# A change to a kernel

A Trainium2 kernel in Tile for eight cores. Each change is traced through the code before it is run; then its result is given, and at the end why.

## The inputs

From the reference program:

~~~python
kernel_name = 'mk_recurrent_d2_jaxref_r8_71ac75'
~~~

The reference program's inputs, by name, type and shape, before any split over the cores:

~~~text
L0_attn_x: bfloat16 [4, 1024, 128]
L0_attn_W_in: bfloat16 [128, 512]
L0_attn_conv_w: bfloat16 [256, 4]
L0_attn_conv_b: bfloat16 [256]
L0_attn_W_x: bfloat16 [256, 96]
L0_attn_W_dt: bfloat16 [64, 256]
L0_attn_b_dt: bfloat16 [256]
L0_attn_A_log: bfloat16 [256, 16]
L0_attn_D_param: bfloat16 [256]
L0_attn_W_out: bfloat16 [256, 128]
L0_ffn_gate_w: bfloat16 [8, 128]
L0_ffn_w1: bfloat16 [8, 128, 352]
L0_ffn_w2: bfloat16 [8, 352, 128]
L0_ffn_w3: bfloat16 [8, 128, 352]
L0_ffn_sw1: bfloat16 [128, 192]
L0_ffn_sw2: bfloat16 [192, 128]
L0_ffn_sw3: bfloat16 [128, 192]
L1_attn_queries: bfloat16 [4, 32, 128]
L1_attn_combiners: bfloat16 [4, 128, 32]
L1_ffn_gate_w: bfloat16 [8, 128]
L1_ffn_w_gate: bfloat16 [8, 128, 176]
L1_ffn_w_up: bfloat16 [8, 128, 176]
L1_ffn_w_down: bfloat16 [8, 176, 128]
L1_ffn_sw_gate: bfloat16 [128, 176]
L1_ffn_sw_up: bfloat16 [128, 176]
L1_ffn_sw_down: bfloat16 [176, 128]
L1_ffn_shared_gate_w: bfloat16 [1, 128]
~~~

## The kernel

This version passes the check below. Lines that stand in the diff are not repeated here, as marked.

~~~python
# ... lines 1 to 3 stand in the diff
from concourse.replica_groups import get_hbm_peer
ACT = mybir.ActivationFunctionType
ALU = mybir.AluOpType
AX = mybir.AxisListType
ET = mybir.EngineType
BF = mybir.dt.bfloat16
F16 = mybir.dt.float16
F32 = mybir.dt.float32
G8 = [list(range(8))]
NT0 = 24
NT1 = 13
LN_EXP = "natural_log_exp_and_others"
def input_shard_spec():
    return {
        "L0_attn_x": (("core_a", "core_b"), None, None),
        "L0_attn_W_dt": (None, "hbm"),
        "L0_attn_b_dt": ("hbm",),
        "L0_attn_A_log": ("hbm", None),
        "L0_attn_D_param": ("hbm",),
    }
def _consts():
    p = np.arange(128)
    ident = np.eye(128)
# ... lines 27 to 33 stand in the diff
    id_d = nc.inline_tensor(id_np, name="const_id")
    cb_d = nc.inline_tensor(cb_np, name="const_bf")
    V, S, P, T, Q = nc.vector, nc.scalar, nc.gpsimd, nc.tensor, nc.sync
    I = ins
    with (
# ... lines 39 to 46 stand in the diff
            return lambda name, dt=F32: ps.tile([128, 512], dt, name=name, tag=tag, bufs=bufs)
        mm, hp = bank("mm", 1), bank("h", 5)
        S.preload_act_table_set(LN_EXP)
        pid = nc.partition_id()
        h = nc.snap(pid % 2)
        yrecv = [W([128, 256], F16, f"yrecv{c}") for c in range(2)]
        grecv = W([128, 128], F16, "grecv")
        every = [W([128, 8, 256], BF, f"every{c}") for c in range(2)]
        shared = [yrecv[0][:], yrecv[1][:], grecv[:], every[0][:], every[1][:]]
# ... lines 56 to 62 stand in the diff
        rows = W([48, 128], BF, "rows")
        wx = W([128, 2, 96], BF, "wx")
        wdt = W([64, 128], BF, "wdt")
        wout = W([128, 2, 128], BF, "wout")
        w1 = W([128, 8, 352], BF, "w1")
        w3 = W([128, 8, 352], BF, "w3")
        w2 = W([128, 22, 128], BF, "w2")
        sw1 = W([128, 192], BF, "sw1")
        sw3 = W([128, 192], BF, "sw3")
        sw2 = W([128, 2, 128], BF, "sw2")
        qs = W([128, 128], BF, "qs")
        cs = W([128, 4, 32], BF, "cs")
        v1 = W([128, 8, 176], BF, "v1")
        v3 = W([128, 8, 176], BF, "v3")
        v2 = W([128, 11, 128], BF, "v2")
        sv1 = W([128, 176], BF, "sv1")
        sv3 = W([128, 176], BF, "sv3")
        sv2 = W([128, 2, 128], BF, "sv2")
        def ld(eng, dst, src):
            eng.dma_start(out=dst, in_=src)
        ld(Q, x[:, 0:2], xd[:, 0:2])
        ld(S, win[:].rearrange("p a b -> p (a b)"), I["L0_attn_W_in"][:, :])
# ... lines 85 to 139 stand in the diff
                    V.bn_aggr(mv[:, b, i, :], st[:, 2 * b + i, :])
# ... lines 141 to 200 stand in the diff
            e, t1, l = sp("e"), sp("t1"), sp("l")
            S.activation(e[:], pd[:], ACT.Exp, bias=bdtf)
            V.tensor_scalar(t1[:], e[:], 22026.0, 1.0, ALU.min, ALU.add)
            S.activation(l[:], t1[:], ACT.Ln)
# ... lines 205 to 215 stand in the diff
                if c == 0:
                    V.tensor_copy(dst[:, cc_], pb[:])
                else:
                    S.activation(dst[:, cc_], pb[:], ACT.Copy)
        urep, dA, hs, dbs, py = {}, {}, {}, {}, {}
        def decay(c, g):
            cc_ = slice(c * 512, (c + 1) * 512)
            if c == 0 and g < 3:
                ur = hp(f"pu{g}")
                T.matmul(ur[:], rep[:, 128 * g:128 * g + 128], u[:, cc_], start=True, stop=True)
            else:
                ur = r.tile([128, 512], BF, name=f"ur{c}_{g}", tag="ur", bufs=8)
                Q.dma_start(out=ur[:], in_=u[8 * g:8 * g + 8, cc_].unsqueeze(1).broadcast_to([8, 16, 512]))
            urep[c, g] = ur
            pr = hp(f"pr{c}_{g}")
            T.matmul(pr[:], rep[:, 128 * g:128 * g + 128], dt[:, cc_], start=True, stop=True)
            da = r.tile([128, 512], F32, name=f"da{c}_{g}", tag="da", bufs=16)
            S.activation(da[:], pr[:], ACT.Exp, scale=Aneg[:, g:g + 1])
            dA[c, g] = da
        def dbx(c, g):
            cc_ = slice(c * 512, (c + 1) * 512)
            db = r.tile([128, 512], BF, name=f"db{c}_{g}", tag="db", bufs=6)
            (V if c == 0 and g < 3 else P).tensor_tensor(db[:], urep[c, g][:], brep[:, cc_], ALU.mult)
            dbs[c, g] = db
        def scan(c, g):
            cc_ = slice(c * 512, (c + 1) * 512)
            if g == 0:
                py[c] = ps.tile([128, 512], F32, name=f"py{c}", tag="y", bufs=1)
                T.matmul(py[c][:], diagD[:], xc[:, bass.ds(h, 1), cc_].squeeze(1), start=True, stop=False)
            hh = r.tile([128, 512], BF, name=f"hh{c}_{g}", tag="hh", bufs=19)
# ... lines 246 to 252 stand in the diff
            flat = src[:].rearrange("p e i -> p (e i)")
            for j in range(n):
                lo, hi = j * 128, j * 128 + 128
                e0, e1 = lo // width, (hi - 1) // width
                if e0 == e1:
                    res.append([(flat[:, lo:hi], e0)])
                    continue
                b = e1 * width - lo
                ta = W([128, 2, 128], BF, f"{pre}{j}")
                P.memset(ta[:], 0.0)
                P.tensor_copy(ta[:, 0, 0:b], flat[:, lo:lo + b])
                P.tensor_copy(ta[:, 1, b:128], flat[:, lo + b:hi])
                res.append([(ta[:, 0, :], e0), (ta[:, 1, :], e1)])
            return res
# ... lines 267 to 335 stand in the diff
            def moe0(j):
                m = 128 if j < 23 else 64
                p1, p3 = hp(f"m1_{j}"), hp(f"m3_{j}")
                if j < 22:
                    g_l, ups, dn = w1f[:, j * 128:j * 128 + 128], up0[j], w2[:, j, :]
                else:
                    s0 = (j - 22) * 128
                    g_l, ups, dn = sw1[:, s0:s0 + m], [(sw3[:, s0:s0 + m], None)], sw2[0:m, j - 22, :]
                T.matmul(p1[0:m, :], g_l, xnOf, start=True, stop=True)
                for i, (wt, e) in enumerate(ups):
                    T.matmul(p3[0:m, :], wt, xnOf if e is None else xe[:, e, :], start=i == 0, stop=i == len(ups) - 1)
# ... lines 347 to 353 stand in the diff
                else:
                    V.tensor_tensor(ac[0:m, :], sl[0:m, :], p3[0:m, :], ALU.mult)
                T.matmul(acc0[:], dn, ac[0:m, :], start=j == 0, stop=j == NT0 - 1)
            nj = 0
            for g in range(16):
                if g >= 3:
                    dbx(0, g)
                scan(0, g)
                while nj < min(NT0, (g - 1) * 2 if g > 2 else g):
                    moe0(nj)
                    nj += 1
            zs = W([128, 1024], F16, "zs")
            for c in range(2):
                pz = mm(f"pz{c}")
                T.matmul(pz[:], win[:, bass.ds(h + 2, 1), :].squeeze(1), xnT[:, 4 + c * 512:4 + (c + 1) * 512], start=True, stop=True)
                S.activation(zs[:, c * 512:(c + 1) * 512], pz[:], ACT.Silu)
            g0T = W([128, 512], F32, "g0T")
            S.activation(g0T[:], acc0[:], ACT.Silu)
            yg = [W([128, 512], F16, f"yg{c}") for c in range(2)]
            def gate_send(c):
                V.tensor_tensor(yg[c][:], py[c][:], zs[:, c * 512:(c + 1) * 512], ALU.mult)
                for arm in tc.SwitchCoreId([ET.Pool], n=128):
                    pr = get_hbm_peer(arm.pa)
                    o = 256 * (1 - arm.logical % 2)
                    cc.remote_dma(yrecv[c][:], yg[c][:, o:o + 256], remote_sem=cc.sems[c],
                                  pid=pr.peer_pid, routing_id=pr.peer_routing_id, dma_engine_mask=pr.peer_dma_mask)
                cc.wait_inc(cc.sems[c], 16, acquire=[yrecv[c][:]])
            S.preload_act_table_set(LN_EXP)
            for g in range(6):
                decay(1, g)
                dbx(1, g)
            gate_send(0)
# ... lines 386 to 392 stand in the diff
                T.transpose(pg0[:, k * 128:(k + 1) * 128], g0T[:, k * 128:(k + 1) * 128], identf[:])
            V.tensor_copy(g0[:].rearrange("p a b -> p (a b)"), pg0[:])
            pqT = mm("pqT", BF)
            T.transpose(pqT[:, 0:128], qs[:], ident[:])
            qT = W([128, 128], BF, "qT")
            V.tensor_copy(qT[:], pqT[:, 0:128])
            xtb = W([128, 4, 128], F16, "xtb")
            x1 = W([128, 4, 128], F32, "x1")
            xnb, g1 = [None, None], [None, None]
            def layer1(c):
                bk = mm if c == 0 else hp
                ks = slice(2 * c, 2 * c + 2)
                psT = bk(f"psT{c}")
                own = yg[c][:].rearrange("p (b q i) -> p b i q", b=2, i=2)[:, bass.ds(h, 1)].squeeze(1)
                oth = yrecv[c][:].rearrange("p (q i) -> p i q", i=2)
                for i in range(2):
                    T.matmul(psT[:, i * 128:(i + 1) * 128], own[:, i, :], wout[:, bass.ds(h, 1), :].squeeze(1), start=True, stop=False)
                    T.matmul(psT[:, i * 128:(i + 1) * 128], oth[:, i, :], wout[:, bass.ds(1 - h, 1), :].squeeze(1), start=False, stop=True)
                V.tensor_tensor(x1[:, ks, :], psT[:, 0:256].rearrange("p (a b) -> p a b", b=128), g0[:, ks, :], ALU.mult)
                V.tensor_tensor(x1[:, ks, :], x1[:, ks, :], x[:, bass.ds(h + 2 * c, 1), :, :].squeeze(1), ALU.add)
                pxT = bk(f"pxT{c}")
                for i in range(2):
                    T.transpose(pxT[:, i * 128:(i + 1) * 128], x1[:, 2 * c + i, :], identf[:])
                x1T = W([128, 256], F32, f"x1T{c}")
                s1_ = W([128, 2, 6], F32, f"st1{c}")
                m1 = W([128, 2, 2], F32, f"mv1{c}")
                for i in range(2):
                    V.bn_stats(s1_[:, i, :], x1[:, 2 * c + i, :])
                    V.bn_aggr(m1[:, i, :], s1_[:, i, :])
                rs = W([128, 2], F32, f"rs{c}")
                S.activation(rs[:], m1[:, :, 1], ACT.Ln, bias=eps[:])
                S.activation(rs[:], rs[:], ACT.Exp, scale=-0.5)
                S.activation(x1T[:], pxT[:, 0:256], ACT.Copy)
                ptk = bk(f"ptk{c}", F16)
                for i in range(2):
                    V.tensor_scalar(xtb[:, 2 * c + i, :], x1[:, 2 * c + i, :], m1[:, i, 0:1], rs[:, i:i + 1], ALU.subtract, ALU.mult)
                    T.transpose(ptk[:, i * 128:(i + 1) * 128], xtb[:, 2 * c + i, :], identh[:])
                xb = W([128, 256], F16, f"xb{c}")
                V.tensor_copy(xb[:], ptk[:, 0:256])
# ... lines 432 to 451 stand in the diff
                V.tensor_copy(cT1[:], pc1[0:9, 0:256])
# ... lines 453 to 464 stand in the diff
                    acc1[c] = ps.tile([128, 512], F32, name=f"acc1{c}", tag="acc", bufs=1)
                acc = acc1[c]
                n = min(2, NT1 - j0)
                p1, p3 = hp(f"n1_{c}{j0}"), hp(f"n3_{c}{j0}")
                m = 128
                dns = []
                for k in range(n):
                    j = j0 + k
                    m = 128 if j < 12 else 48
                    if j < 11:
                        g_l, ups, dn = v1f[:, j * 128:j * 128 + 128], up1[j], v2[:, j, :]
                    else:
                        s0 = (j - 11) * 128
                        g_l, ups, dn = sv1[:, s0:s0 + m], [(sv3[:, s0:s0 + m], 8)], sv2[0:m, j - 11, :]
                    dns.append(dn)
                    ks = slice(k * 256, (k + 1) * 256)
                    T.matmul(p1[0:m, ks], g_l, xb[:], start=True, stop=True)
                    for i, (wt, e) in enumerate(ups):
                        T.matmul(p3[0:m, ks], wt, xe1[:, e, :], start=i == 0, stop=i == len(ups) - 1)
                f = n * 256
# ... lines 485 to 493 stand in the diff
                pgt = mm(f"pgt{c}", F16)
                for i in range(2):
                    T.transpose(pgt[:, i * 128:(i + 1) * 128], gt[:, i * 128:(i + 1) * 128], identh[:])
                g1[c] = pgt
# ... lines 498 to 520 stand in the diff
            gm = W([128, 128], F16, "gm")
            V.scalar_tensor_tensor(gm[:], pg[:, 0:128], 1.0 / 64, bmask, ALU.mult, ALU.mult)
            for arm in tc.SwitchCoreId([ET.Pool], n=128):
# ... lines 524 to 531 stand in the diff
            T.matmul(pP[:, 0:128], grecv[:], csf, start=False, stop=True)
            P1 = W([128, 128], F16, "P1")
            V.tensor_copy(P1[:], pP[:, 0:128])
            pM = mm("pM")
            T.matmul(pM[:, 0:128], qT[:], P1[:], start=True, stop=True)
            MB = W([128, 128], F16, "MB")
            V.scalar_tensor_tensor(MB[:], pM[:, 0:128], 64.0, bmask, ALU.mult, ALU.mult)
            pS = mm("pS")
            for k in range(4):
                c, i = k // 2, k % 2
                T.matmul(pS[:, k * 128:(k + 1) * 128], xnb[c][:, i * 128:(i + 1) * 128], MB[:], start=True, stop=True)
            s1 = W([128, 4, 128], F32, "s1")
# ... lines 544 to 557 stand in the diff
~~~

## The check

Each version is built for the chip and then run in the instruction-level simulator with its race detector on. The run must end, and the outputs must be finite and agree with the reference within bounds. A version can fail by a data race, a semaphore race, a deadlock, NaN or inf, wrong values, a read of memory that it has not written, or a refusal by the build. The simulator fills memory that was never written with NaN and refuses most reads of bytes that still belong to an earlier tile. Tile gives a tile its slot at its first write; tiles of one tag take their slots in the order in which the code first writes them, while other ready work may be reordered; a deadlock over slots is found when the kernel is built.

## Change 1, to the kernel above

~~~diff
--- before.py
+++ after.py
@@ -1,3 +1,4 @@
+import contextlib
 import ml_dtypes
 import numpy as np
 from concourse import bass, mybir
@@ -27,7 +28,8 @@
     ysel = np.zeros((128, 248))
     ysel[p, 120 + p // 16] = 1.0
     bmask = (p[:, None] // 32 == p[None, :] // 32).astype(np.float64)
-    return [a.astype(ml_dtypes.bfloat16) for a in (ident, np.concatenate([ysel, bmask], 1))]
+    rmask = np.stack([p >= 176 * e % 128 for e in range(1, 8)], 1).astype(np.float64)
+    return [a.astype(ml_dtypes.bfloat16) for a in (ident, np.concatenate([ysel, bmask, rmask], 1))]
 def kernel(tc, ins, outs):
     nc = tc.nc
     id_np, cb_np = _consts()
@@ -39,8 +41,12 @@
         tc.sbuf_pool(name="w", bufs=1) as w,
         tc.sbuf_pool(name="r", bufs=3) as r,
         tc.psum_pool(name="ps", bufs=1) as ps,
-        tc.manual_schedule(engines={ET.Activation, ET.SP}),
+        contextlib.ExitStack() as order,
     ):
+        def schedule(*engines):
+            order.close()
+            order.enter_context(tc.manual_schedule(engines=set(engines)))
+        schedule(ET.Activation, ET.SP, ET.PE, ET.DVE)
         def W(shape, dt, name):
             return w.tile(shape, dt, name=name)
         def bank(tag, bufs):
@@ -56,7 +62,7 @@
         x = W([128, 4, 2, 128], BF, "x")
         xd = I["L0_attn_x"][0].rearrange("(b p i) d -> p b i d", p=128, i=2)
         ident = W([128, 128], BF, "ident")
-        cb = W([128, 376], BF, "cb")
+        cb = W([128, 383], BF, "cb")
         rep = W([128, 2048], BF, "rep")
         win = W([128, 4, 128], BF, "win")
         cwb = W([128, 2, 128, 4], BF, "cwb")
@@ -85,55 +91,65 @@
         ld(Q, ident[:], id_d[:, :])
         ld(S, cwb[:].rearrange("p a b c -> p (a b c)"), I["L0_attn_conv_w"].rearrange("d k -> (d k)").unsqueeze(0).broadcast_to([128, 1024]))
         ld(Q, x[:, 2:4], xd[:, 2:4])
-        ld(P, rows[16:18, :], I["L0_attn_conv_b"].rearrange("(k d) -> k d", k=2))
+        ld(S, rows[16:18, :], I["L0_attn_conv_b"].rearrange("(k d) -> k d", k=2))
+        ld(Q, wx[:], I["L0_attn_W_x"].rearrange("(k p) c -> p k c", p=128))
+        ld(Q, wdt[:], I["L0_attn_W_dt"][:, :])
         ld(P, rows[0:16, :], I["L0_attn_A_log"].rearrange("(g a) n -> g (a n)", g=16))
         ld(P, rows[18:19, :], I["L0_attn_b_dt"][:].unsqueeze(0))
         ld(P, rows[19:20, :], I["L0_attn_D_param"][:].unsqueeze(0))
         ld(P, rows[20:28, :], I["L0_ffn_gate_w"][:, :])
         ld(P, rows[28:36, :], I["L1_ffn_gate_w"][:, :])
         ld(P, rows[36:37, :], I["L1_ffn_shared_gate_w"][:, :])
-        ld(Q, wx[:], I["L0_attn_W_x"].rearrange("(k p) c -> p k c", p=128))
-        ld(Q, wdt[:], I["L0_attn_W_dt"][:, :])
-        ld(Q, w3[:], I["L0_ffn_w3"].rearrange("e d i -> d e i"))
-        ld(Q, w1[:], I["L0_ffn_w1"].rearrange("e d i -> d e i"))
-        ld(Q, cb[:], cb_d[:, :])
-        ld(Q, w2[:], I["L0_ffn_w2"].rearrange("e i d -> (e i) d").rearrange("(j p) d -> p j d", p=128))
-        ld(Q, sw1[:], I["L0_ffn_sw1"][:, :])
-        ld(Q, sw3[:], I["L0_ffn_sw3"][:, :])
-        ld(Q, sw2[:, 0, :], I["L0_ffn_sw2"][0:128, :])
-        ld(Q, sw2[0:64, 1, :], I["L0_ffn_sw2"][128:192, :])
-        ld(Q, wout[:], I["L0_attn_W_out"].rearrange("(k p) d -> p k d", p=128))
-        ld(Q, v3[:], I["L1_ffn_w_up"].rearrange("e d i -> d e i"))
-        ld(Q, v1[:], I["L1_ffn_w_gate"].rearrange("e d i -> d e i"))
-        ld(Q, v2[:], I["L1_ffn_w_down"].rearrange("e i d -> (e i) d").rearrange("(j p) d -> p j d", p=128))
-        ld(Q, sv1[:], I["L1_ffn_sw_gate"][:, :])
-        ld(Q, sv3[:], I["L1_ffn_sw_up"][:, :])
-        ld(Q, sv2[:, 0, :], I["L1_ffn_sw_down"][0:128, :])
-        ld(Q, sv2[0:48, 1, :], I["L1_ffn_sw_down"][128:176, :])
-        ld(Q, qs[:], I["L1_attn_queries"].rearrange("a e k -> (a e) k"))
-        ld(Q, cs[:], I["L1_attn_combiners"].rearrange("a k g -> k a g"))
-        ysel, bmask = cb[:, 0:248], cb[:, 248:376]
+        def late_loads():
+            ld(Q, w3[:], I["L0_ffn_w3"].rearrange("e d i -> d e i"))
+            ld(Q, cb[:], cb_d[:, :])
+            ld(Q, w1[:], I["L0_ffn_w1"].rearrange("e d i -> d e i"))
+            ld(Q, w2[:], I["L0_ffn_w2"].rearrange("e i d -> (e i) d").rearrange("(j p) d -> p j d", p=128))
+            ld(Q, sw1[:], I["L0_ffn_sw1"][:, :])
+            ld(Q, sw3[:], I["L0_ffn_sw3"][:, :])
+            ld(Q, sw2[:, 0, :], I["L0_ffn_sw2"][0:128, :])
+            ld(Q, sw2[0:64, 1, :], I["L0_ffn_sw2"][128:192, :])
+            ld(Q, wout[:], I["L0_attn_W_out"].rearrange("(k p) d -> p k d", p=128))
+            ld(Q, v3[:], I["L1_ffn_w_up"].rearrange("e d i -> d e i"))
+            ld(Q, v1[:], I["L1_ffn_w_gate"].rearrange("e d i -> d e i"))
+            ld(Q, v2[:], I["L1_ffn_w_down"].rearrange("e i d -> (e i) d").rearrange("(j p) d -> p j d", p=128))
+            ld(Q, sv1[:], I["L1_ffn_sw_gate"][:, :])
+            ld(Q, sv3[:], I["L1_ffn_sw_up"][:, :])
+            ld(Q, sv2[:, 0, :], I["L1_ffn_sw_down"][0:128, :])
+            ld(Q, sv2[0:48, 1, :], I["L1_ffn_sw_down"][128:176, :])
+            ld(Q, qs[:], I["L1_attn_queries"].rearrange("a e k -> (a e) k"))
+            ld(Q, cs[:], I["L1_attn_combiners"].rearrange("a k g -> k a g"))
+        ysel, bmask, rmask = cb[:, 0:248], cb[:, 248:376], cb[:, 376:383]
+        warm = W([128, 512], BF, "warm")
+        V.memset(warm[:], 0.0)
         eps = W([128, 1], F32, "eps")
         V.memset(eps[:], 1e-5)
-        identh = W([128, 128], F16, "identh")
-        V.tensor_copy(identh[:], ident[:])
+        xnT = W([128, 4 + 1024], F16, "xnT")
+        V.memset(xnT[:, 0:4], 0.0)
+        for k in range(16):
+            pwm = hp(f"warm{k}")
+            T.matmul(pwm[:], warm[:, 0:128], warm[:], start=True, stop=True)
         identf = W([128, 128], F32, "identf")
         P.tensor_copy(identf[:], ident[:])
         onesb = W([128, 128], BF, "onesb")
-        P.memset(onesb[:], 1.0)
-        warm = W([128, 512], BF, "warm")
-        V.memset(warm[:], 0.0)
-        for k in range(18):
-            pwm = hp(f"warm{k}")
-            T.matmul(pwm[:], warm[:, 0:128], warm[:], start=True, stop=True)
+        P.memset(onesb[:], 1.0 / 128)
         P.tensor_copy(rep[:].rearrange("p (d n) -> p d n", n=16), ident[:].unsqueeze(2).broadcast_to([128, 128, 16]))
+        wxr = W([128, 2, 2, 128], BF, "wxr")
+        for k in range(2):
+            for q in range(2):
+                P.tensor_copy(wxr[:, k, q].rearrange("p (r n) -> p r n", n=16), wx[:, k, 64 + 16 * q:80 + 16 * q].unsqueeze(1).broadcast_to([128, 8, 16]))
         st = W([128, 8, 6], F32, "st")
         mv = W([128, 4, 2, 2], F32, "mv")
         rstd = W([128, 4, 2], F32, "rstd")
         xn = W([128, 4, 2, 128], F16, "xn")
-        xnT = W([128, 4 + 1024], F16, "xnT")
-        V.memset(xnT[:, 0:4], 0.0)
-        for c in range(2):
+        identh = W([128, 128], F16, "identh")
+        wk = W([128, 2, 4, 128], F16, "wk")
+        xc = W([128, 2, 1024], F16, "xc")
+        wxT = W([64, 256], BF, "wxT")
+        weff = W([128, 256], F16, "weff")
+        cols = W([128, 37], F32, "cols")
+        cbf, bdtf, dparf = cols[:, 16:18], cols[:, 18:19], cols[:, 19:20]
+        def ln_stats(c):
             for b in (2 * c, 2 * c + 1):
                 for i in range(2):
                     V.bn_stats(st[:, 2 * b + i, :], x[:, b, i, :])
@@ -141,60 +157,66 @@
             bs = slice(2 * c, 2 * c + 2)
             S.activation(rstd[:, bs, :], mv[:, bs, :, 1], ACT.Ln, bias=eps[:])
             S.activation(rstd[:, bs, :], rstd[:, bs, :], ACT.Exp, scale=-0.5)
+        def ln_apply(c):
+            for b in (2 * c, 2 * c + 1):
+                for i in range(2):
+                    V.tensor_scalar(xn[:, b, i, :], x[:, b, i, :], mv[:, b, i, 0:1], rstd[:, b, i:i + 1], ALU.subtract, ALU.mult)
+        def ln_transpose(c):
             pt = hp(f"ptx{c}", F16)
             for b in (2 * c, 2 * c + 1):
                 for i in range(2):
-                    V.tensor_scalar(xn[:, b, i, :], x[:, b, i, :], mv[:, b, i, 0:1], rstd[:, b, i:i + 1], ALU.subtract, ALU.mult)
                     k = 2 * (b - 2 * c) + i
                     T.transpose(pt[:, k * 128:(k + 1) * 128], xn[:, b, i, :], identh[:])
             V.tensor_copy(xnT[:, 4 + c * 512:4 + (c + 1) * 512].rearrange("q (b p i) -> q b i p", b=2, i=2),
                           pt[:].rearrange("q (b i p) -> q b i p", b=2, i=2))
-        wk = W([128, 2, 4, 128], F16, "wk")
+        def fold(k):
+            V.tensor_tensor(wk[:, k], win[:, k, :].unsqueeze(1).broadcast_to([128, 4, 128]), cwb[:, k].rearrange("p d k -> p k d"), ALU.mult)
+        def inproj(c, k):
+            px = hp(f"px{c}{k}")
+            for j in range(4):
+                T.matmul(px[:], wk[:, k, j, :], xnT[:, c * 512 + j + 1:c * 512 + j + 513], start=j == 0, stop=j == 3)
+            S.activation(xc[:, k, c * 512:(c + 1) * 512], px[:], ACT.Silu, bias=cbf[:, k:k + 1])
+        ln_stats(0)
+        V.tensor_copy(identh[:], ident[:])
+        fold(0)
+        ln_apply(0)
+        ln_stats(1)
+        ln_transpose(0)
+        fold(1)
+        ln_apply(1)
+        V.tensor_copy(w3[:, 0, 0:1], xn[:, 0, 0, 0:1])
+        V.tensor_copy(w1[:, 0, 0:1], xn[:, 0, 0, 0:1])
+        late_loads()
+        pw = mm("pw", BF)
         for k in range(2):
-            V.tensor_tensor(wk[:, k], win[:, k, :].unsqueeze(1).broadcast_to([128, 4, 128]), cwb[:, k].rearrange("p d k -> p k d"), ALU.mult)
-        prw = mm("prw", BF)
+            T.transpose(pw[0:64, k * 128:(k + 1) * 128], wx[:, k, 0:64], ident[:])
+        prw = ps.tile([128, 512], BF, name="prw", tag="acc", bufs=1)
         T.transpose(prw[:, 0:37], rows[0:37, :], ident[0:37, 0:37])
-        cols = W([128, 37], F32, "cols")
         V.tensor_copy(cols[:], prw[:, 0:37])
-        cbf, bdtf, dparf = cols[:, 16:18], cols[:, 18:19], cols[:, 19:20]
-        gwb = W([128, 17], BF, "gwb")
-        V.tensor_copy(gwb[:], prw[:, 20:37])
-        V.tensor_scalar(cols[:, 36:37], cols[:, 36:37], -1.0, None, ALU.mult)
-        V.tensor_scalar(gwb[:, 16:17], gwb[:, 16:17], -1.0, None, ALU.mult)
+        V.tensor_copy(wxT[:], pw[0:64, 0:256])
         Aneg = W([128, 16], F32, "Aneg")
         S.activation(Aneg[:], cols[:, 0:16], ACT.Exp)
         V.tensor_scalar(Aneg[:], Aneg[:], -1.0, None, ALU.mult)
-        xc = W([128, 2, 1024], F16, "xc")
-        for c in range(2):
-            cc_ = slice(c * 512, (c + 1) * 512)
-            for k in range(2):
-                px = hp(f"px{c}{k}")
-                for j in range(4):
-                    T.matmul(px[:], wk[:, k, j, :], xnT[:, c * 512 + j + 1:c * 512 + j + 513], start=j == 0, stop=j == 3)
-                S.activation(xc[:, k, cc_], px[:], ACT.Silu, bias=cbf[:, k:k + 1])
-        pw = mm("pw", BF)
-        for k in range(2):
-            T.transpose(pw[0:64, k * 128:(k + 1) * 128], wx[:, k, 0:64], ident[:])
-        wxT = W([64, 256], BF, "wxT")
-        V.tensor_copy(wxT[:], pw[0:64, 0:256])
+        inproj(0, 0)
+        ln_transpose(1)
+        inproj(0, 1)
         pw2 = mm("pw2")
         for k in range(2):
             T.matmul(pw2[:, k * 128:(k + 1) * 128], wxT[:, k * 128:(k + 1) * 128], wdt[:], start=True, stop=True)
-        weff = W([128, 256], F16, "weff")
         V.tensor_copy(weff[:], pw2[:, 0:256])
-        wxr = W([128, 2, 2, 128], BF, "wxr")
-        for k in range(2):
-            for q in range(2):
-                P.tensor_copy(wxr[:, k, q].rearrange("p (r n) -> p r n", n=16), wx[:, k, 64 + 16 * q:80 + 16 * q].unsqueeze(1).broadcast_to([128, 8, 16]))
+        inproj(1, 0)
+        inproj(1, 1)
+        gwb = W([128, 17], BF, "gwb")
+        V.tensor_copy(gwb[:], prw[:, 20:37])
         diagD = W([128, 128], F16, "diagD")
         P.tensor_scalar(diagD[:], ident[:], dparf, None, ALU.mult)
         brep = W([128, 1024], F16, "brep")
         crep = W([128, 1024], F16, "crep")
         dt = W([128, 1024], BF, "dt")
         u = W([128, 1024], BF, "u")
-        def dt_part(c):
+        def dt_part(c, meanwhile=lambda: None):
             cc_ = slice(c * 512, (c + 1) * 512)
-            pd = hp(f"pd{c}")
+            pd = ps.tile([128, 512], F32, name=f"pd{c}", tag="acc", bufs=1)
             for k in range(2):
                 T.matmul(pd[:], weff[:, k * 128:(k + 1) * 128], xc[:, k, cc_], start=k == 0, stop=k == 1)
             sp = lambda name: r.tile([128, 512], F32, name=f"{name}{c}", tag="sp", bufs=3)
@@ -205,11 +227,13 @@
             V.scalar_tensor_tensor(e[:], t1[:], -1.0, e[:], ALU.add, ALU.subtract)
             V.tensor_scalar(e[:], e[:], -2e-3, -1.0, ALU.max, ALU.mult)
             V.tensor_tensor(l[:], l[:], e[:], ALU.add)
+            meanwhile()
             V.scalar_tensor_tensor(dt[:, cc_], pd[:], bdtf, l[:], ALU.add, ALU.max)
             V.tensor_tensor(u[:, cc_], dt[:, cc_], xc[:, bass.ds(h, 1), cc_].squeeze(1), ALU.mult)
-        def bc_part(c):
+        def bc_part(c, qs_=(0, 1)):
             cc_ = slice(c * 512, (c + 1) * 512)
-            for q, dst in enumerate((brep, crep)):
+            for q in qs_:
+                dst = (brep, crep)[q]
                 pb = hp(f"pb{c}{q}")
                 for k in range(2):
                     T.matmul(pb[:], wxr[:, k, q], xc[:, k, cc_], start=k == 0, stop=k == 1)
@@ -246,7 +270,7 @@
             V.tensor_tensor_scan(hh[:], dA[c, g][:], dbs[c, g][:], 0.0 if c == 0 else hs[0, g][:, 511:512], ALU.mult, ALU.add)
             hs[c, g] = hh
             hc = r.tile([128, 512], BF, name=f"hc{c}_{g}", tag="hc", bufs=4)
-            (P if g % 2 == 1 and g < 14 else V).tensor_tensor(hc[:], hh[:], crep[:, cc_], ALU.mult)
+            (P if (g % 4 != 0 if c == 0 else g % 2 == 1) and g < 14 else V).tensor_tensor(hc[:], hh[:], crep[:, cc_], ALU.mult)
             T.matmul(py[c][:], ysel[:, 120 - 8 * g:248 - 8 * g], hc[:], start=False, stop=g == 15)
         def split_tiles(src, width, n, pre):
             res = []
@@ -267,69 +291,65 @@
         with tc.collective(replica_groups=G8, shared_outs=shared, sems=5) as cc:
             cc.wait_entry_barrier(synchronizes=shared)
             S.preload_act_table_set(LN_EXP)
-            dt_part(0)
-            bc_part(0)
+            pto = hp("pto", BF)
+            for c in range(2):
+                for i in range(2):
+                    T.transpose(pto[:, (2 * c + i) * 128:(2 * c + i + 1) * 128], x[:, bass.ds(h + 2 * c, 1), i, :].squeeze(1), ident[:])
+            xTo = W([128, 512], F32, "xTo")
+            V.tensor_copy(xTo[:], pto[:])
+            pgm = mm("pgm")
+            T.matmul(pgm[:, 0:17], onesb[:], gwb[:], start=True, stop=True)
+            gwc = W([128, 17], F32, "gwc")
+            V.tensor_tensor(gwc[:], cols[:, 20:37], pgm[:, 0:17], ALU.subtract)
+            pl = mm("pl")
+            for j in range(4):
+                T.matmul(pl[:, j * 8:j * 8 + 8], xTo[:, j * 128:(j + 1) * 128], gwc[:, 0:8], start=True, stop=True)
             xnO = W([128, 2, 2, 128], F16, "xnO")
+            ro = W([128, 2, 2], F32, "ro")
+            lg = W([128, 4, 8], F32, "lg")
+            m8 = W([128, 4, 8], F32, "m8")
+            mk = W([128, 4, 8], F32, "mk")
+            for c in range(2):
+                V.tensor_copy(ro[:, c, :], rstd[:, bass.ds(h + 2 * c, 1), :].squeeze(1))
+            V.tensor_tensor(lg[:], pl[:, 0:32].rearrange("p (a b) -> p a b", b=8), ro[:].rearrange("p a b -> p (a b)").unsqueeze(2).broadcast_to([128, 4, 8]), ALU.mult)
+            for j in range(4):
+                V.max(m8[:, j, :], lg[:, j, :])
+            V.tensor_tensor(mk[:], lg[:], m8[:, :, 1:2].broadcast_to([128, 4, 8]), ALU.is_ge)
+            V.tensor_tensor(lg[:], lg[:], m8[:, :, 0:1].broadcast_to([128, 4, 8]), ALU.subtract)
             for c in range(2):
                 V.tensor_copy(xnO[:, c], xnT[:, bass.ds(h * 256 + (4 + 512 * c), 256)].rearrange("q (p i) -> q i p", i=2))
-            pto = mm("pto", BF)
-            for c in range(2):
-                for i in range(2):
-                    T.transpose(pto[:, (2 * c + i) * 128:(2 * c + i + 1) * 128], x[:, bass.ds(h + 2 * c, 1), i, :].squeeze(1), ident[:])
-            xTo = W([128, 512], BF, "xTo")
-            V.tensor_copy(xTo[:], pto[:])
-            pl = mm("pl")
-            for j in range(4):
-                T.matmul(pl[:, j * 8:j * 8 + 8], xTo[:, j * 128:(j + 1) * 128], gwb[:, 0:8], start=True, stop=True)
-            T.matmul(pl[:, 32:49], onesb[:], gwb[:], start=True, stop=True)
-            gs = W([128, 17], F32, "gs")
-            V.tensor_copy(gs[:], pl[:, 32:49])
-            mo = W([128, 2, 2], F32, "mo")
-            ro = W([128, 2, 2], F32, "ro")
-            for c in range(2):
-                V.tensor_copy(mo[:, c, :], mv[:, bass.ds(h + 2 * c, 1), :, 0].squeeze(1))
-                V.tensor_copy(ro[:, c, :], rstd[:, bass.ds(h + 2 * c, 1), :].squeeze(1))
-            def logits(pre, pl_, n, m, gsum, mean, rs):
-                lg = W([128, n, m], F32, pre + "lg")
-                tg = W([128, n, m], F32, pre + "tg")
-                V.tensor_tensor(tg[:], gsum.unsqueeze(1).broadcast_to([128, n, m]), mean.unsqueeze(2).broadcast_to([128, n, m]), ALU.mult)
-                V.tensor_tensor(lg[:], pl_.rearrange("p (a b) -> p a b", b=m), tg[:], ALU.subtract)
-                V.tensor_tensor(lg[:], lg[:], rs.unsqueeze(2).broadcast_to([128, n, m]), ALU.mult)
-                m8 = W([128, n, 8], F32, pre + "m8")
-                for j in range(n):
-                    V.max(m8[:, j, :], lg[:, j, 0:8])
-                mk = W([128, n, 8], F32, pre + "mk")
-                V.tensor_tensor(mk[:], lg[:, :, 0:8], m8[:, :, 1:2].broadcast_to([128, n, 8]), ALU.is_ge)
-                V.tensor_tensor(lg[:, :, 0:8], lg[:, :, 0:8], m8[:, :, 0:1].broadcast_to([128, n, 8]), ALU.subtract)
-                S.activation(lg[:], lg[:], ACT.Exp)
-                return lg, mk
+            sm = W([128, 4], F32, "sm")
+            cmb = W([128, 4, 8], F16, "cmb")
+            def combine0():
+                bc_part(0, (0,))
+                V.reduce_sum(sm[:], lg[:], AX.X)
+                V.tensor_tensor(lg[:], lg[:], mk[:], ALU.mult)
+                V.reciprocal(sm[:], sm[:])
+                V.tensor_tensor(cmb[:], lg[:], sm[:].unsqueeze(2).broadcast_to([128, 4, 8]), ALU.mult)
+            S.activation(lg[:], lg[:], ACT.Exp)
+            dt_part(0, combine0)
+            pc = mm("pc", F16)
             for g in range(3):
                 decay(0, g)
-                dbx(0, g)
-            ex, mk = logits("a", pl[:, 0:32], 4, 8, gs[:, 0:8], mo[:].rearrange("p a b -> p (a b)"), ro[:].rearrange("p a b -> p (a b)"))
-            sm = W([128, 4], F32, "sm")
-            V.reduce_sum(sm[:], ex[:], AX.X)
-            V.reciprocal(sm[:], sm[:])
-            V.tensor_tensor(ex[:], ex[:], mk[:], ALU.mult)
-            cmb = W([128, 4, 8], F16, "cmb")
-            V.tensor_tensor(cmb[:], ex[:], sm[:].unsqueeze(2).broadcast_to([128, 4, 8]), ALU.mult)
-            pc = mm("pc", F16)
             for j in range(4):
                 T.transpose(pc[0:8, j * 128:(j + 1) * 128], cmb[:, j, :], identh[:])
+            for g in range(3):
+                dbx(0, g)
+            bc_part(0, (1,))
             cT = W([8, 512], F16, "cT")
             V.tensor_copy(cT[:], pc[0:8, :])
+            schedule(ET.Activation, ET.SP)
             xe = W([128, 8, 512], F16, "xe")
             xnOf = xnO[:].rearrange("p a i b -> p (a i b)")
-            for e in range(8):
-                pe = hp(f"pe{e}")
-                T.matmul(pe[:], identh[0:8, e:e + 1].broadcast_to([8, 128]), cT[:], start=True, stop=True)
-                V.tensor_tensor(xe[:, e, :], xnOf, pe[:], ALU.mult)
             for g in range(3, 8):
                 decay(0, g)
             dt_part(1)
-            for g in range(8, 16):
-                decay(0, g)
             bc_part(1)
+            for e in range(8):
+                pe = mm(f"pe{e}")
+                T.matmul(pe[:], identh[0:8, e:e + 1].broadcast_to([8, 128]), cT[:], start=True, stop=True)
+                V.tensor_tensor(xe[:, e, :], xnOf, pe[:], ALU.mult)
+                decay(0, 8 + e)
             up0 = split_tiles(w3, 352, 22, "w3s")
             w1f = w1[:].rearrange("p e i -> p (e i)")
             acc0 = ps.tile([128, 512], F32, name="acc0", tag="acc", bufs=1)
@@ -347,7 +367,7 @@
                 sl = r.tile([128, 512], F16, name=f"sl{j}", tag="sl", bufs=3)
                 S.activation(sl[0:m, :], p1[0:m, :], ACT.Silu)
                 ac = r.tile([128, 512], F16, name=f"ac{j}", tag="ac", bufs=3)
-                if j % 3:
+                if j % 4:
                     up = r.tile([128, 512], F16, name=f"up{j}", tag="up", bufs=2)
                     S.activation(up[0:m, :], p3[0:m, :], ACT.Copy)
                     V.tensor_tensor(ac[0:m, :], sl[0:m, :], up[0:m, :], ALU.mult)
@@ -386,7 +406,12 @@
             for g in range(6, 8):
                 decay(1, g)
             up1 = split_tiles(v3, 176, 11, "v3s")
-            v1f = v1[:].rearrange("p e i -> p (e i)")
+            rmf = W([128, 7], F32, "rmf")
+            P.tensor_copy(rmf[:], rmask)
+            v2m = W([128, 7, 128], BF, "v2m")
+            for e in range(1, 8):
+                P.tensor_scalar(v2m[:, e - 1, :], v2[:, 176 * e // 128, :], rmf[:, e - 1:e], None, ALU.mult)
+            v1f, v3f = v1[:].rearrange("p e i -> p (e i)"), v3[:].rearrange("p e i -> p (e i)")
             g0 = W([128, 4, 128], F32, "g0")
             pg0 = mm("pg0")
             for k in range(4):
@@ -432,20 +457,30 @@
                 xnb[c] = xb
                 pl1 = bk(f"pl1{c}")
                 for i in range(2):
-                    T.matmul(pl1[:, i * 9:i * 9 + 9], x1T[:, i * 128:(i + 1) * 128], cols[:, 28:37], start=True, stop=True)
-                if c == 0:
-                    for g in range(8, 16):
-                        decay(1, g)
-                ex, mk = logits(f"b{c}", pl1[:, 0:18], 2, 9, gs[:, 8:17], m1[:, :, 0], rs[:])
-                V.tensor_tensor(ex[:, :, 0:8], ex[:, :, 0:8], mk[:], ALU.mult)
-                den = W([128, 2, 2], F32, f"den{c}")
-                V.reduce_sum(den[:, :, 0], ex[:, :, 0:8], AX.X)
-                V.tensor_scalar(den[:, :, 1], ex[:, :, 8], 1.0, None, ALU.add)
-                V.reciprocal(den[:], den[:])
-                cm = W([128, 2, 9], F16, f"cm{c}")
-                V.tensor_tensor(cm[:, :, 0:8], ex[:, :, 0:8], den[:, :, 0:1].broadcast_to([128, 2, 8]), ALU.mult)
-                V.tensor_copy(cm[:, :, 8], den[:, :, 1])
-                pc1 = bk(f"pc1{c}", F16)
+                    T.matmul(pl1[:, i * 9:i * 9 + 9], x1T[:, i * 128:(i + 1) * 128], gwc[:, 8:17], start=True, stop=True)
+                return xb, (pl1, rs)
+            def router1(c, pl1, rs):
+                lg1 = W([128, 2, 9], F32, f"lg1{c}")
+                m18 = W([128, 2, 8], F32, f"m18{c}")
+                th = W([128, 2, 2], F32, f"th{c}")
+                V.tensor_tensor(lg1[:], pl1[:, 0:18].rearrange("p (a b) -> p a b", b=9), rs[:].unsqueeze(2).broadcast_to([128, 2, 9]), ALU.mult)
+                for i in range(2):
+                    V.max(m18[:, i, :], lg1[:, i, 0:8])
+                V.tensor_tensor(th[:, :, 0], m18[:, :, 0], m18[:, :, 1], ALU.subtract)
+                V.tensor_copy(th[:, :, 1], lg1[:, :, 8])
+                S.activation(th[:], th[:], ACT.Tanh, scale=0.5)
+                wlo = W([128, 2], F32, f"wlo{c}")
+                V.tensor_scalar(wlo[:], th[:, :, 0], -0.5, 0.5, ALU.mult, ALU.add)
+                cm = W([128, 2, 9], F16 if c == 0 else F32, f"cm{c}")
+                V.tensor_scalar(cm[:, :, 8], th[:, :, 1], 0.5, 0.5, ALU.mult, ALU.add)
+                ge = W([128, 2, 8], F32, f"ge{c}")
+                for i in range(2):
+                    V.tensor_scalar(ge[:, i, :], lg1[:, i, 0:8], m18[:, i, 0:1], th[:, i, 0:1], ALU.is_ge, ALU.mult)
+                    V.tensor_scalar(cm[:, i, 0:8], lg1[:, i, 0:8], m18[:, i, 1:2], wlo[:, i:i + 1], ALU.is_ge, ALU.mult)
+                V.tensor_tensor(cm[:, :, 0:8], cm[:, :, 0:8], ge[:], ALU.add)
+                return cm
+            def scale1(c, xb, cm):
+                pc1 = mm(f"pc1{c}", F16)
                 for i in range(2):
                     T.transpose(pc1[0:9, i * 128:(i + 1) * 128], cm[:, i, :], identh[:])
                 cT1 = W([9, 256], F16, f"cT1{c}")
@@ -453,12 +488,12 @@
                 xe1 = W([128, 9, 256], F16, f"xe1{c}")
                 for e0 in range(0, 9, 2):
                     n = min(2, 9 - e0)
-                    pe1 = bk(f"pe1{c}{e0}")
+                    pe1 = mm(f"pe1{c}{e0}")
                     for k in range(n):
                         T.matmul(pe1[:, k * 256:(k + 1) * 256], identh[0:9, e0 + k:e0 + k + 1].broadcast_to([9, 128]), cT1[:], start=True, stop=True)
                     V.tensor_tensor(xe1[:, e0:e0 + n, :], xb[:].unsqueeze(1).broadcast_to([128, n, 256]),
                                     pe1[:, 0:n * 256].rearrange("p (a b) -> p a b", b=256), ALU.mult)
-                return xb, xe1
+                return xe1
             acc1 = [None, None]
             def moe1(c, xb, xe1, j0):
                 if j0 == 0:
@@ -485,9 +520,49 @@
                 sl = r.tile([128, 512], F16, name=f"tl{c}{j0}", tag="sl", bufs=3)
                 S.activation(sl[0:m, 0:f], p1[0:m, 0:f], ACT.Silu)
                 ac = r.tile([128, 512], F16, name=f"tc{c}{j0}", tag="ac", bufs=3)
-                V.tensor_tensor(ac[0:m, 0:f], sl[0:m, 0:f], p3[0:m, 0:f], ALU.mult)
+                up = r.tile([128, 512], F16, name=f"tu{c}{j0}", tag="up", bufs=2)
+                S.activation(up[0:m, 0:f], p3[0:m, 0:f], ACT.Copy)
+                V.tensor_tensor(ac[0:m, 0:f], sl[0:m, 0:f], up[0:m, 0:f], ALU.mult)
                 for k in range(n):
                     T.matmul(acc[:, 0:256], dns[k], ac[0:m, k * 256:(k + 1) * 256], start=j0 + k == 0, stop=j0 + k == NT1 - 1)
+            def up_down(j0, xb):
+                n = min(2, NT1 - j0)
+                p1, p3 = hp(f"q1_{j0}"), hp(f"q3_{j0}")
+                m = 128
+                for k in range(n):
+                    j = j0 + k
+                    m = 128 if j < 12 else 48
+                    if j < 11:
+                        g_l, u_l = v1f[:, j * 128:j * 128 + 128], v3f[:, j * 128:j * 128 + 128]
+                    else:
+                        s0 = (j - 11) * 128
+                        g_l, u_l = sv1[:, s0:s0 + m], sv3[:, s0:s0 + m]
+                    ks = slice(k * 256, (k + 1) * 256)
+                    T.matmul(p1[0:m, ks], g_l, xb[:], start=True, stop=True)
+                    T.matmul(p3[0:m, ks], u_l, xb[:], start=True, stop=True)
+                f = n * 256
+                sl = r.tile([128, 512], F16, name=f"ql{j0}", tag="sl", bufs=3)
+                S.activation(sl[0:m, 0:f], p1[0:m, 0:f], ACT.Silu)
+                ac = r.tile([128, 512], F16, name=f"qc{j0}", tag="qc", bufs=7)
+                if j0 % 4 == 0:
+                    up = r.tile([128, 512], F16, name=f"qu{j0}", tag="up", bufs=2)
+                    S.activation(up[0:m, 0:f], p3[0:m, 0:f], ACT.Copy)
+                    V.tensor_tensor(ac[0:m, 0:f], sl[0:m, 0:f], up[0:m, 0:f], ALU.mult)
+                else:
+                    V.tensor_tensor(ac[0:m, 0:f], sl[0:m, 0:f], p3[0:m, 0:f], ALU.mult)
+                return ac
+            def expert_parts(e):
+                if e == 8:
+                    return [(11, 128, sv2[:, 0, :]), (12, 48, sv2[0:48, 1, :])]
+                lo, hi = 176 * e, 176 * e + 176
+                res = []
+                for j in range(lo // 128, (hi - 1) // 128 + 1):
+                    if j * 128 < lo:
+                        res.append((j, 128, v2m[:, e - 1, :]))
+                    else:
+                        m = min(128, hi - j * 128)
+                        res.append((j, m, v2[0:m, j, :]))
+                return res
             def moe1_end(c):
                 gt = W([128, 256], F16, f"gt{c}")
                 S.activation(gt[:], acc1[c][:, 0:256], ACT.Silu)
@@ -498,23 +573,28 @@
             for g in range(4):
                 scan(1, g)
             with tc.high_priority():
-                a0 = layer1(0)
-            nj = 0
+                xb0, l0_ = layer1(0)
+            for g in range(8, 16):
+                decay(1, g)
+            with tc.high_priority():
+                cm0 = router1(0, *l0_)
+                a0 = xb0, scale1(0, xb0, cm0)
             for g in range(4, 16):
                 if g >= 6:
                     dbx(1, g)
                 scan(1, g)
-                if g >= 7 and nj < NT1:
-                    moe1(0, *a0, nj)
-                    nj += 2
-            gate_send(1)
+            for j0 in range(0, NT1, 2):
+                moe1(0, *a0, j0)
             res = W([128, 4, 128], F32, "res")
             resb = W([128, 4, 128], BF, "resb")
             gt0 = W([128, 256], F16, "gt0s")
             moe1_end(0)
             V.tensor_copy(gt0[:], g1[0][:, 0:256])
-            S.preload_act_table_set(LN_EXP)
-            a1 = layer1(1)
+            with tc.high_priority():
+                gate_send(1)
+                S.preload_act_table_set(LN_EXP)
+                xb1, l1_ = layer1(1)
+                cm1 = router1(1, *l1_)
             pg = mm("pg")
             for j in range(4):
                 T.matmul(pg[:, 0:128], xtb[:, j, :], xtb[:, j, :], start=j == 0, stop=j == 3)
@@ -524,8 +604,23 @@
                 pr = get_hbm_peer(arm.pa)
                 cc.remote_dma(grecv[:], gm[:], remote_sem=cc.sems[2], pid=pr.peer_pid, routing_id=pr.peer_routing_id, dma_engine_mask=pr.peer_dma_mask)
             cc.wait_inc(cc.sems[2], 16, acquire=[grecv[:]])
-            for j0 in range(0, NT1, 2):
-                moe1(1, *a1, j0)
+            acts = [up_down(j0, xb1) for j0 in range(0, NT1, 2)]
+            gacc = W([128, 2, 128], F32, "gacc")
+            for e0 in range(0, 9, 2):
+                tag = ("acc", "y")[e0 // 2 % 2]
+                po = ps.tile([128, 2, 2, 128], F32, name=f"po{e0}", tag=tag, bufs=1)
+                for e in range(e0, min(9, e0 + 2)):
+                    parts = expert_parts(e)
+                    for i in range(2):
+                        for n, (j, m, wd) in enumerate(parts):
+                            o = j % 2 * 256 + i * 128
+                            T.matmul(po[:, e - e0, i, :], acts[j // 2][0:m, o:o + 128], wd, start=n == 0, stop=n == len(parts) - 1)
+                for e in range(e0, min(9, e0 + 2)):
+                    for i in range(2):
+                        if e == 0:
+                            V.tensor_scalar(gacc[:, i, :], po[:, e - e0, i, :], cm1[:, i, e:e + 1], None, ALU.mult)
+                        else:
+                            V.scalar_tensor_tensor(gacc[:, i, :], po[:, e - e0, i, :], cm1[:, i, e:e + 1], gacc[:, i, :], ALU.mult, ALU.add)
             csf = cs[:].rearrange("p a g -> p (a g)")
             pP = mm("pP")
             T.matmul(pP[:, 0:128], gm[:], csf, start=True, stop=False)
@@ -544,14 +639,14 @@
             V.tensor_copy(s1[:], pS[:].rearrange("p (a b) -> p a b", b=128))
             def finish(c, gt):
                 ks = slice(2 * c, 2 * c + 2)
-                V.tensor_tensor(res[:, ks, :], gt.rearrange("p (a b) -> p a b", b=128), s1[:, ks, :], ALU.mult)
+                V.tensor_tensor(res[:, ks, :], gt, s1[:, ks, :], ALU.mult)
                 V.tensor_tensor(resb[:, ks, :], res[:, ks, :], x1[:, ks, :], ALU.add)
                 n = cc.remote_dma_broadcast_einops(every[c][:], resb[:, ks, :].rearrange("p a b -> p (a b)"), remote_sem=cc.sems[3 + c], repeat="R p f -> S p R f")
                 cc.wait_inc(cc.sems[3 + c], n, acquire=[every[c][:]])
-            finish(0, gt0[:])
-            moe1_end(1)
-            finish(1, g1[1][:, 0:256])
+            finish(0, gt0[:].rearrange("p (a b) -> p a b", b=128))
+            S.activation(gacc[:], gacc[:], ACT.Silu)
+            finish(1, gacc[:])
         for c in range(2):
-            for k in range(8):
-                o = outs[0][k // 2].rearrange("(c h p i) d -> p h c (i d)", c=2, h=2, i=2)
-                (Q if k % 2 else S).dma_start(out=o[:, k % 2, c], in_=every[c][:, k, :])
+            for hh in range(2):
+                o = outs[0].rearrange("b (c h p i) d -> h c p b (i d)", c=2, h=2, i=2)[hh, c]
+                (Q if hh else S).dma_start(out=o, in_=every[c][:].rearrange("p (b h) f -> p h b f", h=2)[:, hh])
~~~

### Trace

1. Hunks in order.
- `_consts` gains `rmask`; `cb` grows from 376 to 383 columns.
- The manual schedule becomes an `ExitStack`, first holding ACT, SP, PE and DVE, later `schedule(ET.Activation, ET.SP)`.
- Loads are reordered; `late_loads()` follows two DVE writes into `w3` and `w1`.
- The prologue is split into `ln_stats`, `fold` and `inproj`; `prw` and `pd` move to tag `acc`.
- Router 0 uses mean-free weights `gwc`; `xTo` becomes F32.
- `split_tiles` gains `rmf` and `v2m` beside it.
- Router 1 uses Tanh; `scale1` runs for c=0 only.
- `up_down`, `expert_parts`, tag `qc` (bufs 7), `gacc`, and `po` tiles in tags `acc` and `y` replace `moe1(1)`.
- Output DMAs are merged.

2. Constants. 248 + 128 + 7 = 383 matches `cb` and `cb[:, 376:383]`. `176 * e % 128` for e=1..7 gives 48, 96, 16, 64, 112, 32, 80. The shape is [128, 7]. Closed.

3. Can the late loads race the two marker writes? `V.tensor_copy(w3[:, 0, 0:1], ...)` precedes the DMA that overwrites all of `w3`, a write after write on one tile that Tile orders. `cb` is loaded before its first readers in the code, and `wx` loads before the `wxr` copies. Closed.

4. PSUM `acc` slot under program order. `prw` is written by the transpose, then read by `cols` and `gwb`. The `gwb` copy, on DVE, stands before `pd0`'s matmul in the code and does not need `pd0`. `pd0` is last read by the `dt` op, `pd1` likewise, and only then does `acc0` come. No cycle.

5. Do the five `h` slots suffice with PE and DVE fixed? `pto` is released by the `xTo` copy and `pb00` by its DVE copy in `combine0`. The decays then write pu0, pr0, pu1, pr1, pu2, pr2. The sixth tile needs a slot; pr0's reader is `S.activation(da...)`, earlier on ACT. Even pu0's reader, `dbx(0, 0)`, needs only pu0 and `brep`, both ready. The `mm` chain pw, pw2, pgm, pl, pc, pe0 has each reader before the next writer. Closed.

6. `ur` has 8 slots. With 3..10 of c=0 live, the eleventh waits for `dbx(0, 3)` on Pool, which needs only loaded data. ACT exponentials read `pr`, not `ur`, so only SP stalls. For c=1, tile 14 waits on `dbx(1, 6)`; its `db` slot is freed by scans 0 to 3. Closed.

7. Router 0 values. `onesb` of 1/128 gives the column mean, so x·(gw − mean gw) equals x·gw − mean(x)·sum(gw), the old formula. Exp, sum before masking, reciprocal and product keep the old result.

8. Router 1 values. With t = tanh((l1−l2)/2), the top expert gets 0.5 − 0.5t + t and the second 0.5 − 0.5t, the two-way softmax. The shared weight 0.5 + 0.5·tanh(l/2) is the sigmoid; the negation of column 36 is gone along with the old exp form. Scalars are F32 pairs, so each pair has the same dtype, as the Trainium skill's VectorE page requires of two pointer scalars. `cm1` is F32 for its later use as a scalar.

9. Expert parts. e=1 covers 176..351: tile 1 masked below 48, then tile 2 with m=96. e=4 covers 704..879: tile 5 masked below 64, then tile 6 with m=112. e=7: tile 9 masked, then tile 10 with m=128. Tile 12 uses 48 rows in `acts[6]`. Scaling after the down product is linear, hence equal.

10. `po` is 2·2·128·4 = 2048 bytes, one bank. Groups (e, i) run one after another; each `start` clears bits but not finished data, as the Trainium skill's PSUM page states. The `y` slot opens after `gate_send(1)` reads `py[1]`. Closed.

11. Output. The old `k = 2b + h` mapping matches `"p (b h) f -> p h b f"` against `[hh, c]`. `finish(1, gacc[:])` has shape [128, 2, 128], matching `s1[:, ks, :]`. Closed.

12. Does SBUF hold the new tiles? Pool `r`, bytes per partition: sp 3·2048 = 6144, ur 8192, da 16·2048 = 32768, db 6144, hh 19456, hc 4096, sl 3072, ac 3072, up 2048, qc 7168. The sum is 92160.

13. Pool `w`. Shared receive tiles 9472; x to cwb 10240, giving 19712. rows, wx, wdt, wout 1408: 21120. w1, w3, w2 16896: 38016. sw and qs/cs 1792: 39808. v1, v3, v2 8448 and sv 1216: 49472. warm 1024, xnT 2056, identf, identh, onesb 1024, wxr 1024, xn, wk, xc 8192: 62792. wxT, weff, diagD 1280 and brep, crep, dt, u 8192: 72264. Small prologue tiles about 600: 72870.

14. Continued. xnO 1024, xTo 2048, router 0 about 600, cT 1024, xe 8192: about 85760. Spanning w3 tiles number 6 (352·4 is aligned), 3072; v3 tiles 7, 3584: 92420. zs, g0T, yg 6144; rmf and v2m about 1824; g0, qT, xtb, x1 5376: 105760. Two layer1 sets 3328, router 1 about 740, cT1 and xe1 5120: 114950. gt, res, resb, gt0 4096; gm, P1, MB, s1 2816; gacc 1024: about 122880.

15. Total about 122880 + 92160 = 215040 bytes. The Trainium skill's SBUF page gives 224 KiB less 16 KiB scratch, about 208 KiB = 212992. The excess is near 2 KiB. Does the passing code agree? Removing qc 7168, v2m and rmf 1824, gacc 1024 and half of xTo 1024, and adding back the second xe1, cT1 and gt 5632, gives about 209.6 thousand bytes, which fits. Each `W` tile carries its own name in a bufs=1 pool, so no sharing is printed that would recover the difference. The limit is stated as approximate.

16. Order, values, slots and banks close in the steps above. What remains is the SBUF sum, with `tag="qc", bufs=7` as the decisive growth. If the pools are laid out as a plain sum, the build has no space before anything runs. The forecast is a refusal by the build, with real doubt because the margin is small.

Verdict before the run: the build refuses it (chance of passing: 42 in 100).

### Result

The version was refused by the build.

~~~text
ValueError: Not enough space for pool "r" with 90 kb per partition, max_allocated=0 in MemoryType.SB. There was 87.8125 kb per partition left
Pool allocated at kernel.py:51
~~~

## Trying a fix

Steps 12, 15 and 16 found this: step 12's 92160 bytes are the 90 kb asked for pool "r", against 87.8125 kb left. Saving 2.1875 kb is needed; `qc` adds 7 kb while the 19 `hh` slots of equal size fall idle after the scans.

~~~diff
--- before.py
+++ after.py
@@ -544,5 +544,5 @@
                 sl = r.tile([128, 512], F16, name=f"ql{j0}", tag="sl", bufs=3)
                 S.activation(sl[0:m, 0:f], p1[0:m, 0:f], ACT.Silu)
-                ac = r.tile([128, 512], F16, name=f"qc{j0}", tag="qc", bufs=7)
+                ac = r.tile([128, 512], F16, name=f"qc{j0}", tag="hh", bufs=19)
                 if j0 % 4 == 0:
                     up = r.tile([128, 512], F16, name=f"qu{j0}", tag="up", bufs=2)
~~~

Pool "r" falls from 90 to 83 kb, below 87.8125. All 32 scan tiles are written before the seven activations in the code, and their readers, `hc` and the second chunk's scans, need none of them, so slots free without a cycle. Seven live tiles fit in 19 slots, and F16 and BF rows are both 1024 bytes. The remaining risk is a value, scheduling or race fault that the refusal hid. Chance of passing: 82 in 100.

The patched version passed the check.

The run confirms that pool `r` fits and that no second fault hid behind the refusal (the patched version was not run on a chip). The patch cures the shortage and keeps the seven activations. It gives up some freedom: their first writes now wait for slots that scan outputs leave. The `da` tag, also idle after the scans, would be another place to put them; no run tested it.

## Why change 1 failed

The rule comes from the message and the code: a tag in `r` costs its `bufs` times its largest tile for the whole kernel, even while its slots are idle, and that sum must fit in what `w` leaves. Before the change `r` had no `qc` tag, and the second chunk's expert activations shared the three slots of `ac`, because each was used up at once by its down product.

On a chip. The build refuses this version, so no program exists and nothing reaches a chip.

The trace in hindsight. The forecast was right, and for the right cause. Steps 12 to 15 decided it. The `w` sum of about 122880 is near the 123072 implied by a 208 KiB limit, and the excess of about 2048 is really 2240 bytes.

One false step: step 6 says `dbx(0, 3)` "needs only loaded data". It reads `brep[:, cc_]`, which `bc_part` computes by matmul and copy, and `urep[0, 3]`, which a DMA takes from the computed `u`.

The refusal settles step 15's doubt whether the approximate limit binds, and whether anything recovers the difference. The patched version then passed, so the rest of the change brings no other fault that the check finds.

To carry over. When a change adds a tag with its own `bufs` or new persistent tiles to an SBUF nearly full, add up both pools in bytes per partition against about 208 KiB, including the tiles removed. A margin near 2 KiB needs the full sum. Look first for a tag of the same tile size whose slots are idle by then.
